# A change to a kernel

A Trainium2 kernel in Tile for eight cores. Each change is traced through the code before it is run; then its result is given, and at the end why.

## The inputs

From the reference program:

~~~python
kernel_name = 'mk_adaln_d1_jaxref_r8_c24b73'
~~~

The reference program's inputs, by name, type and shape, before any split over the cores:

~~~text
L0_attn_x: bfloat16 [4, 512, 256]
L0_attn_wq: bfloat16 [256, 256]
L0_attn_wk: bfloat16 [256, 256]
L0_attn_wv: bfloat16 [256, 256]
L0_attn_wo: bfloat16 [256, 256]
L0_ffn_gate_w: bfloat16 [32, 256]
L0_ffn_gate_up_proj: bfloat16 [32, 192, 256]
L0_ffn_down_proj: bfloat16 [32, 256, 96]
L0_ffn_shared_gate_w: bfloat16 [512, 256]
L0_ffn_shared_up_w: bfloat16 [512, 256]
L0_ffn_shared_down_w: bfloat16 [256, 512]
L0_ffn_shared_expert_gate_w: bfloat16 [1, 256]
L0_c: bfloat16 [4, 256]
L0_wmod: bfloat16 [256, 1536]
~~~

## The kernel

This version passes the check below.

~~~python
import concourse.bass as bass
import concourse.tile as tile
from concourse import mybir
from concourse.masks import make_identity
AF = mybir.ActivationFunctionType
ALU = mybir.AluOpType
AX = mybir.AxisListType
ET = mybir.EngineType
BF = mybir.dt.bfloat16
F32 = mybir.dt.float32
I32 = mybir.dt.int32
HEADROOM = 80.0
MAX_SPREAD = 148.0
FLAG_AT = 0.99
GROUPS = [list(range(8))]
def input_shard_spec():
    allc = ("core_a", "core_b", "hbm")
    return {
        "L0_attn_x": (("core_a", "core_b"), None, None),
        "L0_c": (("core_a", "core_b"), None),
        "L0_ffn_gate_up_proj": (allc, None, None),
        "L0_ffn_down_proj": (allc, None, None),
        "L0_ffn_shared_gate_w": (allc, None),
        "L0_ffn_shared_up_w": (allc, None),
        "L0_ffn_shared_down_w": (None, allc),
    }
def kernel(tc, ins, outs):
    nc = tc.nc
    x = ins["L0_attn_x"]
    wq, wk, wv, wo = (ins["L0_attn_w" + s] for s in "qkvo")
    gw = ins["L0_ffn_gate_w"]
    gu = ins["L0_ffn_gate_up_proj"]
    dn = ins["L0_ffn_down_proj"]
    sgw, suw, sdw = ins["L0_ffn_shared_gate_w"], ins["L0_ffn_shared_up_w"], ins["L0_ffn_shared_down_w"]
    segw = ins["L0_ffn_shared_expert_gate_w"]
    cin, wmod = ins["L0_c"], ins["L0_wmod"]
    out = outs[0]
    import contextlib
    with contextlib.ExitStack() as st:
        man = contextlib.ExitStack()
        man.enter_context(tc.manual_schedule(engines={ET.PE, ET.Activation, ET.DVE, ET.Pool}))
        cp = st.enter_context(tc.tile_pool(name="const", bufs=1))
        wp = st.enter_context(tc.tile_pool(name="work", bufs=2))
        pa = st.enter_context(tc.tile_pool(name="pacc", bufs=2, space=bass.MemoryType.PSUM))
        pt = st.enter_context(tc.tile_pool(name="ptp", bufs=2, space=bass.MemoryType.PSUM))
        pbig = contextlib.ExitStack()
        pb = pbig.enter_context(tc.tile_pool(name="pbig", bufs=2, space=bass.MemoryType.PSUM))
        def big(dt=F32):
            return pb.tile([128, 1024], dt, name="big", tag="big")
        def acc():
            return pa.tile([128, 512], F32, name="acc", tag="acc")
        def tp(shape, dt):
            return pt.tile(shape, dt, name="tp", tag="tp")
        x_sb = cp.tile([128, 4, 256], BF, name="x_sb")
        xv = x[0].rearrange("(t p) d -> p t d", p=128)
        nc.sync.dma_start(out=x_sb[:, 0:2], in_=xv[:, 0:2])
        nc.scalar.dma_start(out=x_sb[:, 2:4], in_=xv[:, 2:4])
        w_sb = {nm: cp.tile([128, 2, 256], BF, name="w_sb_" + nm) for nm in "kqvo"}
        def wload(eng, nm, w):
            eng.dma_start(out=w_sb[nm][:], in_=w.rearrange("(b p) i -> p b i", p=128))
        cT = cp.tile([128, 2], BF, name="cT")
        nc.scalar.dma_start(out=cT[:], in_=cin[0].rearrange("(k p) -> p k", p=128))
        wload(nc.sync, "k", wk)
        wload(nc.scalar, "q", wq)
        wm = cp.tile([128, 2, 1536], BF, name="wm")
        wmv = wmod.rearrange("(k p) j -> p k j", p=128)
        gu_sb = cp.tile([128, 6, 256], BF, name="gu_sb")
        nc.sync.dma_start(out=gu_sb[:], in_=gu.rearrange("e n d -> (e n) d").rearrange("(j p) d -> p j d", p=128))
        nc.sync.dma_start(out=wm[:, :, 0:512], in_=wmv[:, :, 0:512])
        nc.scalar.dma_start(out=wm[:, :, 512:1536], in_=wmv[:, :, 512:1536])
        wload(nc.sync, "v", wv)
        dn_sb = cp.tile([128, 4, 2, 96], BF, name="dn_sb")
        nc.sync.dma_start(out=dn_sb[:].rearrange("p e b f -> p (e b) f"),
                          in_=dn.rearrange("e n d -> (e n) d").rearrange("(j p) d -> p j d", p=128))
        sh_sb = cp.tile([128, 256], BF, name="sh_sb")
        nc.sync.dma_start(out=sh_sb[0:64], in_=sgw[:, :])
        nc.sync.dma_start(out=sh_sb[64:128], in_=suw[:, :])
        sd_sb = cp.tile([128, 2, 64], BF, name="sd_sb")
        nc.sync.dma_start(out=sd_sb[:], in_=sdw.rearrange("(b p) f -> p b f", p=128))
        gw_sb = cp.tile([33, 256], BF, name="gw_sb")
        nc.sync.dma_start(out=gw_sb[0:32], in_=gw[:, :])
        nc.sync.dma_start(out=gw_sb[32:33], in_=segw[:, :])
        wload(nc.sync, "o", wo)
        pid_sp = nc.sync.partition_id()
        own_sp = pid_sp % 2
        x_own = cp.tile([128, 2, 256], BF, name="x_own")
        nc.sync.dma_start(out=x_own[:], in_=x[0, bass.ds(own_sp * 256, 256), :].rearrange("(t p) d -> p t d", p=128))
        own_pe = nc.tensor.partition_id() % 2
        own_off = own_pe * 256
        wz = cp.tile([128, 512], BF, name="wz")
        ws = cp.tile([128, 1], F32, name="ws")
        wqT = cp.tile([128, 2, 16, 32], BF, name="wqT")
        wkT = cp.tile([128, 2, 16, 32], BF, name="wkT")
        identf = cp.tile([128, 128], F32, name="identf")
        ident = cp.tile([128, 128], BF, name="ident")
        mhalf = cp.tile([128, 4], F32, name="mhalf")
        ones16 = cp.tile([128, 1], F32, name="ones16")
        head = cp.tile([128, 1], F32, name="head")
        hmask = cp.tile([128, 4, 32], BF, name="hmask")
        bones = cp.tile([128, 80], F32, name="bones")
        bo4 = cp.tile([128, 4], F32, name="bo4")
        vaug = cp.tile([128, 4, 16, 17], BF, name="vaug")
        sel = cp.tile([33, 9, 128], BF, name="sel")
        modB = cp.tile([128, 6], F32, name="modB")
        gb = cp.tile([128, 256], F32, name="gb")
        gbr = cp.tile([128, 256], F32, name="gbr")
        gbm = cp.tile([128, 256], F32, name="gbm")
        gbn = cp.tile([128, 256], F32, name="gbn")
        screp = cp.tile([128, 2, 128], BF, name="screp")
        woT = cp.tile([128, 2, 256], BF, name="woT")
        gwf = cp.tile([33, 256], F32, name="gwf")
        gwT = cp.tile([128, 2, 33], F32, name="gwT")
        gs_sb = cp.tile([128, 4, 4, 128], BF, name="gs_sb")
        ds_sb = cp.tile([128, 4, 256], BF, name="ds_sb")
        mv = cp.tile([128, 4, 2], F32, name="mv")
        h_tok = cp.tile([128, 4, 256], BF, name="h_tok")
        rstd = cp.tile([128, 4], F32, name="rstd")
        vcp, acp, gcp = nc.vector.tensor_copy, nc.scalar.copy, nc.gpsimd.tensor_copy
        def warm(n, cols=512):
            p = pt.tile([128, 512], F32, name="tp", tag="tp")
            for _ in range(n):
                nc.tensor.matmul(p[:, 0:cols], wz[:, 0:128], wz[:, 0:cols], start=True, stop=True)
        nc.vector.memset(wz[:], 0.0)
        nc.scalar.activation(ws[:], wz[:, 0:1], AF.Tanh)
        make_identity(nc, identf[:])
        nc.gpsimd.memset(mhalf[:], -0.5)
        nc.gpsimd.memset(bones[:], 0.0)
        nc.gpsimd.memset(hmask[:], 0.0)
        warm(6)
        nc.vector.memset(wkT[:], 0.0)
        nc.vector.memset(wqT[:], 0.0)
        nc.vector.memset(sel[:], 0.0)
        qM = cp.tile([128, 2, 4, 4, 128], BF, name="qM")
        nc.vector.memset(qM[:, 1], 0.0)
        nc.gpsimd.memset(qM[:, 0, 2:4], 0.0)
        bst = [cp.tile([128, 6], F32, name=f"bst{i}") for i in range(4)]
        def bn(i):
            nc.vector.bn_stats(bst[i][:], x_sb[:, i, :])
        def aggr(i):
            nc.vector.bn_aggr(mv[:, i, :], bst[i][:])
        def rs(i):
            nc.vector.tensor_scalar(rstd[:, i:i + 2], mv[:, i:i + 2, 1], 1e-5, None, op0=ALU.add)
            nc.gpsimd.tensor_tensor(rstd[:, i:i + 2], rstd[:, i:i + 2], mhalf[:, 0:2], op=ALU.pow)
        def norm(i):
            nc.vector.tensor_scalar(h_tok[:, i, :], x_sb[:, i, :], mv[:, i, 0:1], rstd[:, i:i + 1],
                                    op0=ALU.subtract, op1=ALU.mult)
        def wtr(nm):
            p = tp([128, 2, 256], BF)
            for k in range(2):
                for b in range(2):
                    nc.tensor.transpose(p[:, k, b * 128:(b + 1) * 128], w_sb[nm][:, b, k * 128:(k + 1) * 128], ident[:])
            return p
        def wev(p, dst, padded, engs):
            for k in range(2):
                if padded:
                    engs[k](dst[:, k, :, 0:16], p[:, k, :].rearrange("p (h d) -> p h d", d=16))
                else:
                    engs[k](dst[:, k, :], p[:, k, :])
        bn(0)
        bn(1)
        vcp(ident[:], identf[:])
        aggr(0)
        aggr(1)
        bn(2)
        rs(0)
        bn(3)
        aggr(2)
        hc = cp.tile([128, 2], F32, name="hc")
        nc.vector.tensor_scalar(hc[:], cT[:], 0.5, None, op0=ALU.mult)
        aggr(3)
        thc = cp.tile([128, 2], F32, name="thc")
        nc.scalar.activation(thc[:], cT[:], AF.Tanh, scale=0.5)
        sc = cp.tile([128, 2], BF, name="sc")
        nc.vector.scalar_tensor_tensor(sc[:], thc[:], 1.0, hc[:], op0=ALU.add, op1=ALU.mult)
        rs(2)
        wev(wtr("k"), wkT, True, (acp, acp))
        nc.vector.tensor_reduce(ones16[:], identf[:, 16:128:32], axis=AX.X, op=ALU.add)
        nc.vector.tensor_reduce(bo4[:], identf[:].rearrange("p (g r) -> p g r", g=4)[:, :, 0:16], axis=AX.X, op=ALU.add)
        wev(wtr("q"), wqT, True, (acp, acp))
        norm(0)
        norm(1)
        modA = cp.tile([128, 4], F32, name="modA")
        pmA = tp([128, 4], F32)
        for q in range(2):
            for b in range(2):
                for k in range(2):
                    nc.tensor.matmul(pmA[:, 2 * q + b:2 * q + b + 1], wm[:, k, q * 256 + b * 128:q * 256 + b * 128 + 128],
                                     sc[:, k:k + 1], start=k == 0, stop=k == 1)
        vcp(modA[:, 0:2], pmA[:, 0:2])
        nc.vector.tensor_scalar(modA[:, 2:4], pmA[:, 2:4], 1.0, None, op0=ALU.add)
        norm(2)
        norm(3)
        nc.vector.tensor_scalar(head[:], ones16[:], HEADROOM, None, op0=ALU.mult)
        vcp(hmask[:, :, 16], bo4[:])
        vcp(bones[:].rearrange("p (b r) -> p b r", r=20)[:, :, 0:4], bo4[:].unsqueeze(1).to_broadcast([128, 4, 4]))
        mine = cp.tile([128, 3, 2, 2, 128], BF, name="mine")
        mine_ds = cp.tile([128, 1280], BF, name="mine_ds")
        every = cp.tile([128, 8, 3 * 512], BF, name="every")
        every_ds = cp.tile([128, 8, 1280], BF, name="every_ds")
        every_d = every_ds[:, :, 0:768]
        every_s = every_ds[:, :, 768:1280]
        def gutr(k):
            p = pa.tile([128, 768], BF, name="acc", tag="acc")
            for j in range(6):
                nc.tensor.transpose(p[:, j * 128:(j + 1) * 128], gu_sb[:, j, k * 128:(k + 1) * 128], ident[:])
            return p[:].rearrange("p (e g f c) -> p g f e c", e=4, g=2, f=3)
        def guev(p, k, g, cpy):
            cpy(mine[:, :, g, k, :].rearrange("p f (e c) -> p f e c", e=4), p[:, g])
        def spread(f, dst, src):
            with tc.collective(replica_groups=GROUPS, shared_outs=[dst[:]], sems=1, stream="w%d" % f) as cc:
                (recv,) = cc.sems
                inc = cc.remote_dma_broadcast_einops(dst[:], src, remote_sem=recv, repeat="R p f -> S p R f")
                cc.wait_inc(recv, inc, acquire=[dst[:]])
        hT = cp.tile([128, 2, 512], BF, name="hT")
        hp = [pb.tile([128, 512], BF, name="big", tag="big") for _ in range(2)]
        def htr(i):
            for k in range(2):
                nc.tensor.transpose(hp[k][:, i * 128:(i + 1) * 128], h_tok[:, i, k * 128:(k + 1) * 128], ident[:])
        wvT = cp.tile([128, 2, 256], BF, name="wvT")
        dcp = cp.tile([128, 2, 3, 4, 32], BF, name="dcp")
        gp0 = gutr(0)
        htr(0)
        htr(1)
        guev(gp0, 0, 0, acp)
        guev(gp0, 0, 1, acp)
        htr(2)
        htr(3)
        nc.vector.tensor_scalar(hT[:, 0, :], hp[0][:], modA[:, 2:3], modA[:, 0:1], op0=ALU.mult, op1=ALU.add)
        nc.scalar.activation(hT[:, 1, :], hp[1][:], AF.Identity, scale=modA[:, 3:4], bias=modA[:, 1:2])
        hold = {}
        pmS = cp.tile([128, 6], F32, name="pmS")
        def mod_a(qi):
            misc, q = hold["misc"], (3, 4, 2)[qi]
            for b in range(2):
                for k in range(2):
                    nc.tensor.matmul(misc[:, 2 * qi + b:2 * qi + b + 1], wm[:, k, q * 256 + b * 128:q * 256 + b * 128 + 128],
                                     sc[:, k:k + 1], start=k == 0, stop=k == 1)
        def mod_ev():
            vcp(pmS[:], hold["misc"][:, 0:6])
        def gwt_pe():
            p = hold["gwt"] = tp([128, 2, 33], F32)
            for k in range(2):
                nc.tensor.transpose(p[:, k, :], gwf[:, k * 128:(k + 1) * 128], identf[0:33, 0:33])
        def gwt_dve():
            vcp(gwT[:], hold["gwt"][:])
        def gb_pe():
            p = hold["gb"] = tp([128, 256], F32)
            for k in range(2):
                nc.tensor.matmul(p[:], screp[:, k, :], wm[:, k, 1280:1536], start=k == 0, stop=k == 1)
        def gb_act():
            acp(gbr[:], hold["gb"][:])
        def mod_dve():
            sg = cp.tile([128, 2], F32, name="sga")
            mg = cp.tile([128, 2], F32, name="mga")
            src = pmS[:, 4:6]
            nc.vector.tensor_scalar(sg[:], src, 0.0, 2.0, op0=ALU.is_ge, op1=ALU.mult)
            nc.vector.tensor_scalar(mg[:], src, 0.25, None, op0=ALU.max)
            vcp(modB[:, 0:2], pmS[:, 0:2])
            nc.vector.scalar_tensor_tensor(mg[:], src, -1.0, mg[:], op0=ALU.mult, op1=ALU.max)
            nc.vector.tensor_scalar(modB[:, 2:4], pmS[:, 2:4], 1.0, None, op0=ALU.add)
            nc.vector.scalar_tensor_tensor(modB[:, 4:6], sg[:], -1.0, mg[:], op0=ALU.add, op1=ALU.mult)
            for b in range(2):
                nc.vector.tensor_scalar(w_sb["o"][:, b, :], w_sb["o"][:, b, :], modB[:, 4 + b:5 + b], None, op0=ALU.mult)
        gp1 = gutr(1)
        pwv = wtr("v")
        guev(gp1, 1, 0, vcp)
        guev(gp1, 1, 1, vcp)
        wev(pwv, wvT, False, (vcp, vcp))
        nc.gpsimd.memset(vaug[:, :, :, 16:17], 1.0)
        spread(0, every, mine[:].rearrange("p f g k c -> p (f g k c)"))
        kT = cp.tile([128, 4, 512], BF, name="kT")
        qT = cp.tile([128, 4, 256], BF, name="qT")
        kab = cp.tile([128, 4], F32, name="kab")
        ksum = cp.tile([128, 4], F32, name="ksum")
        qab = cp.tile([128, 4, 256], BF, name="qab")
        ubd = cp.tile([128, 4, 128], BF, name="ubd")
        def kproj(b, p):
            for k in range(2):
                nc.tensor.matmul(p, wkT[:, k, 4 * b:4 * b + 4, :].rearrange("p h d -> p (h d)"), hT[:, k, :], start=k == 0, stop=k == 1)
        def kevac(b, p, on_act):
            if on_act:
                nc.scalar.activation(kT[:, b, :], p, AF.Identity, bias=ones16[:], accum_out=ksum[:, b:b + 1])
            else:
                nc.vector.tensor_scalar(kT[:, b, :], p, ones16[:], 0.0, op0=ALU.add, op1=ALU.add, accum_out=ksum[:, b:b + 1])
        def kmax_r(b):
            nc.vector.tensor_reduce(kab[:, b:b + 1], kT[:, b, :], axis=AX.X, op=ALU.max, apply_absolute_value=True)
        def kmax_u(b):
            nc.vector.tensor_scalar(ubd[:, b, :], hmask[:].rearrange("p g r -> p (g r)"), kab[:, b:b + 1], -1.0, op0=ALU.mult, op1=ALU.mult)
        def kmax(b):
            kmax_r(b)
            kmax_u(b)
        pq = {}
        def qproj(b, slot):
            for k in range(2):
                nc.tensor.matmul(pq[b], wqT[:, k, 4 * b:4 * b + 4, :].rearrange("p h d -> p (h d)"),
                                 hT[:, k, bass.ds(own_off, 256)], start=slot == 0 and k == 0, stop=k == 1, skip_group_check=True)
        def qabs(b, src, n=1):
            nc.scalar.activation(qab[:, b:b + n, :].rearrange("p b q -> p (b q)"), src, AF.Abs)
        def bound(b):
            nc.tensor.matmul(pq[b], ubd[:, b, :], qab[:, b, :], start=False, stop=True, skip_group_check=True)
        def vproj(i2):
            p = tp([128, 2, 256], F32)
            for j in range(2):
                i = 2 * i2 + j
                for k in range(2):
                    nc.tensor.matmul(p[:, j, :], hT[:, k, i * 128:(i + 1) * 128], wvT[:, k, :], start=k == 0, stop=k == 1)
            return p
        def vevac(i2, p, cpy):
            cpy(vaug[:, 2 * i2:2 * i2 + 2, :, 0:16], p[:].rearrange("p t (h d) -> p t h d", d=16))
        units = [(t, b, gp) for t in range(2) for b in range(4) for gp in range(2)]
        sbuf = {}
        pv = {}
        def masked(u):
            return u >= 4
        def qmask(t, b, cpy=gcp, gs=range(4)):
            for g in gs:
                cpy(qM[32 * g:32 * g + 32, t, b, g, :], qT[32 * g:32 * g + 32, b, t * 128:(t + 1) * 128])
        def scores(u, s):
            t, b, gp = units[u]
            for kt in range(4):
                if masked(u):
                    nc.tensor.matmul(s[:, kt * 256:(kt + 1) * 256], kT[:, b, kt * 128:(kt + 1) * 128],
                                     qM[:, t, b, 2 * gp:2 * gp + 2, :].rearrange("p g q -> p (g q)"), start=True, stop=True)
                    continue
                for j in range(2):
                    g = 2 * gp + j
                    nc.tensor.matmul(s[:, j * 512 + kt * 128:j * 512 + (kt + 1) * 128],
                                     kT[32 * g:32 * g + 32, b, kt * 128:(kt + 1) * 128],
                                     qT[32 * g:32 * g + 32, b, t * 128:(t + 1) * 128], start=True, stop=True)
        def weigh(u, s, pr):
            nc.scalar.activation(pr[:], s[:], AF.Exp)
        def values(u, pr):
            t, b, gp = units[u]
            for j in range(2):
                h = 4 * b + 2 * gp + j
                for kt in range(4):
                    o = kt * 256 + j * 128 if masked(u) else j * 512 + kt * 128
                    nc.tensor.matmul(pv[t][:, h * 17:h * 17 + 17], pr[:, o:o + 128], vaug[:, kt, h, :], start=kt == 0, stop=kt == 3)
        prs = {}
        def expo(u):
            prs[u] = wp.tile([128, 1024], BF, name="pr", bufs=10)
            weigh(u, sbuf[u], prs[u])
        def snext(u, busy=0):
            sbuf[u] = big()
            if busy:
                nc.tensor.matmul(sbuf[u][:, 0:busy], wz[:, 0:128], wz[:, 0:busy], start=True, stop=True)
            scores(u, sbuf[u])
        def dum(t):
            if t not in pv:
                pv[t] = acc()
            for _ in range(2):
                nc.tensor.matmul(pv[t][:, 272:512], wz[:, 0:128], wz[:, 0:240], start=True, stop=True)
        def val(u):
            if units[u][0] not in pv:
                pv[units[u][0]] = acc()
            values(u, prs[u])
        def unit(u):
            expo(u)
            if u + 2 < len(units):
                snext(u + 2)
            val(u)
        def qevac(b, on_act=False):
            if on_act:
                nc.scalar.activation(qT[:, b, :], pq[b], AF.Identity, bias=head[:])
            else:
                nc.vector.tensor_scalar(qT[:, b, :], pq[b], head[:], None, op0=ALU.add)
        bonesv = bones[:, 0:64].rearrange("p (b h) -> p b h", h=16)
        kbd = cp.tile([128, 4, 16], BF, name="kbd")
        kmean = cp.tile([128, 4], F32, name="kmean")
        nmx = cp.tile([16, 1], F32, name="nmx")
        bnd = cp.tile([1, 1], F32, name="bnd")
        flag = cp.tile([1, 1], I32, name="flag")
        def check_a(part):
            if part == 0:
                nc.vector.tensor_scalar(kmean[:], ksum[:], 0.0, None, op0=ALU.max)
                nc.vector.scalar_tensor_tensor(kmean[:], ksum[:], -1.0, kmean[:], op0=ALU.mult, op1=ALU.max)
            else:
                nc.vector.scalar_tensor_tensor(kmean[:], kmean[:], 1.0 / 512.0, kab[:], op0=ALU.mult, op1=ALU.add)
                nc.vector.scalar_tensor_tensor(kbd[:], bonesv, 1.0 / MAX_SPREAD, kmean[:].unsqueeze(2).to_broadcast([128, 4, 16]), op0=ALU.mult, op1=ALU.mult)
        def check_b():
            pc = hold["misc"]
            for b in range(4):
                nc.tensor.matmul(pc[0:16, 256:512], kbd[:, b], qab[:, b, :], start=b == 0, stop=b == 3)
        def check_m():
            nc.vector.tensor_reduce(nmx[:], hold["misc"][0:16, 256:512], axis=AX.X, op=ALU.max)
        def check_c():
            nc.tensor.transpose(hold["misc"][0:1, 16:32], nmx[:], identf[0:16, 0:16])
        def check_d():
            nc.vector.tensor_reduce(bnd[:], hold["misc"][0:1, 16:32], axis=AX.X, op=ALU.max)
            nc.vector.tensor_scalar(flag[:], bnd[:], FLAG_AT, None, op0=ALU.is_gt)
        def rest_a_pe():
            pd = hold["pd"] = tp([128, 768], BF)
            for f in range(3):
                for b in range(2):
                    nc.tensor.transpose(pd[:, f * 256 + b * 128:f * 256 + (b + 1) * 128], dcp[:, b, f].rearrange("p e c -> p (e c)"), ident[:])
        def rest_a_dve():
            vcp(mine_ds[:, 0:768], hold["pd"][:])
        def rest_b_pe():
            ps = hold["ps"] = tp([128, 512], BF)
            for k in range(2):
                nc.tensor.transpose(ps[:, k * 128:(k + 1) * 128], sh_sb[:, k * 128:(k + 1) * 128], ident[:])
            for b in range(2):
                for a in range(2):
                    nc.tensor.transpose(ps[64 * a:64 * a + 64, 256 + b * 128:256 + (b + 1) * 128], sd_sb[:, b, :], ident[:])
        def rest_b_dve():
            vcp(mine_ds[:, 768:1280], hold["ps"][:])
        def wo_pe():
            hold["wo"] = wtr("o")
        def wo_dve():
            wev(hold["wo"], woT, False, (vcp, vcp))
        def gate_b():
            nc.gpsimd.tensor_scalar(gbn[:], gbr[:], 0.0, 2.0, op0=ALU.is_ge, op1=ALU.mult)
            nc.gpsimd.tensor_scalar(gbn[:], gbn[:], -1.0, None, op0=ALU.add)
            nc.gpsimd.tensor_tensor(gbm[:], gbr[:], gbn[:], op=ALU.mult)
            nc.gpsimd.tensor_scalar(gbm[:], gbm[:], 0.25, None, op0=ALU.max)
            nc.gpsimd.tensor_tensor(gb[:], gbm[:], gbn[:], op=ALU.mult)
        for b in range(2):
            gcp(dcp[:, b], dn_sb[:, :, b, :].rearrange("p e (f c) -> p f e c", f=3))
        nc.gpsimd.tensor_copy(gwf[:], gw_sb[:])
        gcp(screp[:], sc[:].unsqueeze(2).to_broadcast([128, 2, 128]))
        def kp(b):
            pk = tp([128, 512], F32)
            kproj(b, pk[:])
            return pk
        pk0 = kp(0)
        q0 = acc()
        pq[0] = q0[:, 0:256]
        qproj(0, 0)
        pk1 = kp(1)
        q1 = acc()
        pq[1] = q1[:, 0:256]
        qproj(1, 0)
        kevac(0, pk0[:], True)
        qabs(0, pq[0])
        kmax(0)
        pk2 = kp(2)
        kevac(1, pk1[:], True)
        qabs(1, pq[1])
        bound(0)
        qevac(0)
        kmax(1)
        kevac(2, pk2[:], True)
        pv0_ = vproj(0)
        snext(0)
        snext(1)
        vevac(0, pv0_, acp)
        q2 = acc()
        pq[2], pq[3] = q2[:, 0:256], q2[:, 256:512]
        qproj(2, 0)
        qproj(3, 1)
        bound(1)
        pk3 = kp(3)
        kmax_r(2)
        qevac(1)
        kmax_u(2)
        expo(0)
        qabs(2, q2[:], 2)
        snext(2)
        kevac(3, pk3[:], False)
        bound(2)
        qevac(2)
        qmask(0, 2)
        qmask(1, 0)
        kmax_r(3)
        check_a(0)
        kmax_u(3)
        check_a(1)
        rest_a_pe()
        expo(1)
        snext(3)
        hold["misc"] = acc()
        pv1_ = vproj(1)
        for qi in range(3):
            mod_a(qi)
        bound(3)
        qevac(3)
        qmask(0, 3, vcp, (0, 1))
        qmask(0, 3, gcp, (2, 3))
        for b in range(1, 4):
            qmask(1, b)
        expo(2)
        snext(4)
        vevac(1, pv1_, vcp)
        check_b()
        check_m()
        expo(3)
        snext(5)
        check_c()
        check_d()
        expo(4)
        snext(6)
        expo(5)
        nmz = cp.tile([128, 2, 4, 4, 32], BF, name="nmz")
        keep = cp.tile([128, 1], F32, name="keep")
        fl = nc.values_load(flag[0:1, 0:1], engines=[ET.PE, ET.DVE, ET.Activation], skip_runtime_bounds_check_because="0/1 from is_gt, only compared")
        with tc.If(fl > 0), nc.allow_low_precision(reason="the row max may be rounded to bf16"):
            nc.vector.memset(nmz[:], 0.0)
            nc.vector.tensor_scalar(keep[:], ones16[:], -1.0, 1.0, op0=ALU.mult, op1=ALU.add)
            for t in range(2):
                for b in range(4):
                    for g in range(4):
                        s = sbuf[5 + g // 2][:, 512 * (g % 2):512 * (g % 2) + 512]
                        nc.tensor.matmul(s, qT[32 * g:32 * g + 16, b, t * 128:(t + 1) * 128], kT[32 * g:32 * g + 16, b, :], start=True, stop=True)
                        nc.vector.tensor_reduce(nmz[:, t, b, g, 16:17], s, axis=AX.X, op=ALU.max, negate=True)
            for t in range(2):
                for b in range(4):
                    s = sbuf[5 + b % 2][:, 0:128]
                    nc.tensor.matmul(s, nmz[:, t, b].rearrange("p g r -> p (g r)"), ident[:], start=True, stop=True)
                    nc.vector.scalar_tensor_tensor(qT[:, b, t * 128:(t + 1) * 128], qT[:, b, t * 128:(t + 1) * 128], keep[:], s,
                                                   op0=ALU.mult, op1=ALU.add)
            for t in range(2):
                for b in range(4):
                    if t or b > 1:
                        qmask(t, b, vcp)
            for u in range(6):
                scores(u, sbuf[6 - u % 2])
                weigh(u, sbuf[6 - u % 2], prs[u])
            scores(6, sbuf[6])
        gcp(sel[0:32, 0:8].rearrange("p r (e f) -> p (r e) f", f=32), ident[0:32, 0:32].unsqueeze(2).to_broadcast([32, 32, 32]))
        nc.gpsimd.memset(sel[32:33, 8], 1.0)
        def relayout(a):
            esv = every_s.rearrange("p (s a) f -> p a s f", a=2)
            gcp(gs_sb[:, :, :, 64 * a:64 * a + 64], esv[:, a, :, 0:256].rearrange("p s (c f) -> p s c f", f=64))
            gcp(ds_sb[64 * a:64 * a + 64], esv[64 * a:64 * a + 64, a, :, 256:512])
        x1 = [cp.tile([128, 256], F32, name=f"x1_{t}") for t in range(2)]
        state = [{}, {}]
        def wtile(t, shape, dt, nm):
            state[t][nm] = wp.tile(shape, dt, name=nm)
            return state[t][nm]
        def dve0(t):
            pvv = pv[t][:, 0:272].rearrange("p (h d) -> p h d", d=17)
            rz = wtile(t, [128, 16, 1], F32, "rz")
            nc.vector.reciprocal(rz[:], pvv[:, :, 16:17])
            at = wtile(t, [128, 16, 16], BF, "at")
            nc.vector.tensor_tensor(at[:], pvv[:, :, 0:16], rz[:].to_broadcast([128, 16, 16]), op=ALU.mult)
        def pe0(t):
            p = state[t]["p"] = tp([128, 2, 128], BF)
            for k in range(2):
                nc.tensor.transpose(p[:, k, :], state[t]["at"][:].rearrange("p h d -> p (h d)")[:, k * 128:(k + 1) * 128], ident[:])
        def dve1(t):
            vcp(wtile(t, [128, 2, 128], BF, "atT")[:], state[t]["p"][:])
        def pe1(t):
            p = state[t]["p"] = tp([128, 256], F32)
            for k in range(2):
                nc.tensor.matmul(p[:], state[t]["atT"][:, k, :], woT[:, k, :], start=k == 0, stop=k == 1)
        def dve2(t):
            nc.vector.tensor_tensor(x1[t][:], state[t]["p"][:], x_own[:, t, :], op=ALU.add)
            b6 = wtile(t, [128, 6], F32, "b6")
            mv2 = wtile(t, [128, 2], F32, "mv2")
            nc.vector.bn_stats(b6[:], x1[t][:])
            nc.vector.bn_aggr(mv2[:], b6[:])
            rs2 = wtile(t, [128, 1], F32, "rs2")
            nc.vector.tensor_scalar(rs2[:], mv2[:, 1:2], 1e-5, None, op0=ALU.add)
            nc.gpsimd.tensor_tensor(rs2[:], rs2[:], mhalf[:, 0:1], op=ALU.pow)
        def dve3(t):
            h2 = wtile(t, [128, 256], F32, "h2")
            nc.vector.tensor_scalar(h2[:], x1[t][:], state[t]["mv2"][:, 0:1], state[t]["rs2"][:], op0=ALU.subtract, op1=ALU.mult)
        def pe3(t):
            p = state[t]["p"] = tp([128, 2, 128], F32)
            for k in range(2):
                nc.tensor.transpose(p[:, k, :], state[t]["h2"][:, k * 128:(k + 1) * 128], identf[:])
        def dve4(t):
            p = state[t]["p"]
            h2T = wtile(t, [128, 2, 128], BF, "h2T")
            h2Tf = wtile(t, [128, 2, 128], F32, "h2Tf")
            for k in range(2):
                if t:
                    nc.scalar.activation(h2Tf[:, k, :], p[:, k, :], AF.Identity, scale=modB[:, 2 + k:3 + k], bias=modB[:, k:k + 1])
                else:
                    nc.vector.tensor_scalar(h2Tf[:, k, :], p[:, k, :], modB[:, 2 + k:3 + k], modB[:, k:k + 1], op0=ALU.mult, op1=ALU.add)
            (acp if t else vcp)(h2T[:], h2Tf[:])
        def pe4(t):
            pl = state[t]["p"] = tp([128, 33], F32)
            for k in range(2):
                nc.tensor.matmul(pl[:], state[t]["h2Tf"][:, k, :], gwT[:, k, :], start=k == 0, stop=k == 1)
        def dve5a(t):
            pl = state[t]["p"]
            m8 = wtile(t, [128, 8], F32, "m8")
            nc.vector.max(m8[:], pl[:, 0:32])
            nm = wtile(t, [128, 1], F32, "nm")
            nc.vector.tensor_scalar(nm[:], m8[:, 0:1], -0.5 if t else -1.0, None, op0=ALU.mult)
        def dve5b(t):
            pl, m8, nm = state[t]["p"], state[t]["m8"], state[t]["nm"]
            ex = wtile(t, [128, 32], F32, "ex")
            z = wtile(t, [128, 1], F32, "z")
            tg = wtile(t, [128, 1], F32, "tg")
            if t:
                nc.scalar.activation(ex[:], pl[:, 0:32], AF.Tanh, scale=0.5, bias=nm[:])
                dn1 = wtile(t, [128, 32], F32, "dn1")
                nc.vector.tensor_scalar(dn1[:], ex[:], -1.0, 1.0, op0=ALU.mult, op1=ALU.add)
                nc.vector.reciprocal(dn1[:], dn1[:])
                nc.vector.scalar_tensor_tensor(ex[:], ex[:], 1.0, dn1[:], op0=ALU.add, op1=ALU.mult, accum_out=z[:])
            else:
                nc.scalar.activation(ex[:], pl[:, 0:32], AF.Exp, bias=nm[:], accum_out=z[:])
            nc.scalar.activation(tg[:], pl[:, 32:33], AF.Tanh, scale=0.5)
            em = wtile(t, [128, 32], F32, "em")
            s4 = wtile(t, [128, 1], F32, "s4")
            nc.vector.scalar_tensor_tensor(em[:], pl[:, 0:32], m8[:, 3:4], ex[:], op0=ALU.is_ge, op1=ALU.mult, accum_out=s4[:])
            den = wtile(t, [128, 1], F32, "den")
            nc.vector.tensor_scalar(den[:], z[:], 1e-20, s4[:], op0=ALU.mult, op1=ALU.add)
            nc.vector.reciprocal(den[:], den[:])
            cb = wtile(t, [128, 33], BF, "cb")
            nc.vector.tensor_scalar(cb[:, 32:33], tg[:], 1.0, 0.5, op0=ALU.add, op1=ALU.mult)
            nc.vector.tensor_scalar(cb[:, 0:32], em[:], den[:], None, op0=ALU.mult)
        def pe5(t):
            p = state[t]["p"] = tp([33, 128], BF)
            nc.tensor.transpose(p[:], state[t]["cb"][:], ident[:])
        def dve6(t):
            vcp(wtile(t, [33, 128], BF, "cbT")[:], state[t]["p"][:])
        def w_pe(t, c):
            if "wt" not in state[t]:
                wtile(t, [128, 9, 128], BF, "wt")
            r0, n = 4 * c, (4, 4, 1)[c]
            p = state[t]["wp", c] = tp([128, n, 128], F32)
            for r in range(n):
                nc.tensor.matmul(p[:, r, :], sel[:, r0 + r, :], state[t]["cbT"][:], start=True, stop=True)
        def w_ev(t, c):
            r0, n = 4 * c, (4, 4, 1)[c]
            acp(state[t]["wt"][:, r0:r0 + n, :], state[t]["wp", c][:])
        gus, hhs = {}, {}
        y = {}
        def gate_up(t, gi):
            f, half = gi // 2, gi % 2
            h2T = state[t]["h2T"]
            gus[t, gi] = [pm.tile([128, 512], F32, name="gu", tag="gu") for _ in range(2)]
            for g in range(2):
                s = gus[t, gi][g]
                for r4 in range(4):
                    for k in range(2):
                        if gi < 6:
                            lw = every[:, half * 4 + r4, f * 512 + (2 * g + k) * 128:f * 512 + (2 * g + k + 1) * 128]
                        else:
                            lw = gs_sb[:, r4, 2 * k + g, :]
                        nc.tensor.matmul(s[:, r4 * 128:(r4 + 1) * 128], lw, h2T[:, k, :], start=k == 0, stop=k == 1)
        aas, bbs = {}, {}
        def silu(t, gi):
            aas[t, gi] = wp.tile([128, 512], BF, name="aa", bufs=3)
            nc.scalar.activation(aas[t, gi][:], gus[t, gi][0][:], AF.Silu)
        def glu_b(t, gi):
            bbs[t, gi] = wp.tile([128, 512], BF, name="bb", bufs=3)
            nc.vector.tensor_tensor(bbs[t, gi][:], aas[t, gi][:], gus[t, gi][1][:], op=ALU.mult)
        def glu_h(t, gi):
            half = gi % 2
            wt = state[t]["wt"]
            hh = wp.tile([128, 4, 128], BF, name="hh", bufs=3)
            wsl = wt[:, half * 4:half * 4 + 4, :] if gi < 6 else wt[:, 8:9, :].to_broadcast([128, 4, 128])
            nc.vector.tensor_tensor(hh[:], bbs[t, gi][:].rearrange("p (r q) -> p r q", r=4), wsl, op=ALU.mult)
            hhs[t, gi] = hh
        def down(t, gi):
            f, half = gi // 2, gi % 2
            if t not in y:
                y[t] = acc()
            for r4 in range(4):
                rw = every_d[:, half * 4 + r4, f * 256:(f + 1) * 256] if gi < 6 else ds_sb[:, r4, :]
                nc.tensor.matmul(y[t][:, 0:256], hhs[t, gi][:, r4, :], rw, start=(gi == 0 and r4 == 0), stop=(gi == 6 and r4 == 3))
        def finish(t):
            yo = wp.tile([128, 256], F32, name="yo")
            nc.vector.tensor_tensor(yo[:], y[t][:, 0:256], gb[:], op=ALU.mult)
            om = cp.tile([128, 256], BF, name=f"om{t}")
            nc.vector.tensor_tensor(om[:], yo[:], x1[t][:], op=ALU.add)
            oe = cp.tile([128, 8, 256], BF, name=f"oe{t}")
            with tc.collective(replica_groups=GROUPS, shared_outs=[oe[:]], sems=1, stream="o%d" % t) as cc:
                (recv,) = cc.sems
                inc = cc.remote_dma_broadcast_einops(oe[:], om[:], remote_sem=recv, repeat="R p f -> S p R f")
                cc.wait_inc(recv, inc, acquire=[oe[:]])
            nc.sync.dma_start(out=out.rearrange("b s d -> (b s) d").rearrange("(r a p) d -> a p r d", r=8, a=2, p=128)[t], in_=oe[:])
        def run(t, *fs):
            for f in fs:
                f(t)
        snext(7)
        expo(6)
        mod_ev()
        mod_dve()
        rest_a_dve()
        for u in range(3):
            val(u)
        snext(8)
        expo(7)
        for u in range(3, 6):
            val(u)
        rest_b_pe()
        rest_b_dve()
        spread(1, every_ds, mine_ds[:])
        snext(9)
        expo(8)
        val(6)
        val(7)
        dve0(0)
        gwt_pe()
        gwt_dve()
        wo_pe()
        snext(10)
        expo(9)
        wo_dve()
        snext(11)
        expo(10)
        run(0, pe0, dve1, pe1, dve2, dve3)
        snext(12)
        expo(11)
        val(8)
        val(9)
        snext(13)
        expo(12)
        run(0, pe3, dve4)
        val(10)
        snext(14)
        expo(13)
        val(11)
        run(0, pe4, dve5a)
        snext(15)
        expo(14)
        dve5b(0)
        val(12)
        val(13)
        expo(15)
        pbig.close()
        pm = st.enter_context(tc.tile_pool(name="pmoe", bufs=4, space=bass.MemoryType.PSUM, reuse_waits="tile"))
        gate_up(0, 0)
        run(0, pe5, dve6)
        val(14)
        val(15)
        relayout(0)
        silu(0, 0)
        gate_up(0, 1)
        w_pe(0, 0)
        w_ev(0, 0)
        w_pe(0, 1)
        w_ev(0, 1)
        silu(0, 1)
        dve0(1)
        glu_b(0, 0)
        glu_h(0, 0)
        run(1, pe0, dve1)
        w_pe(0, 2)
        w_ev(0, 2)
        gb_pe()
        gb_act()
        gate_b()
        G = [(t, g) for t in range(2) for g in range(7)]
        chain = {0: (pe1, dve2), 1: (dve3, pe3, dve4), 2: (pe4, dve5a), 3: (dve5b,), 4: (pe5, dve6),
                 5: (lambda t: w_pe(t, 0), lambda t: w_ev(t, 0), lambda t: w_pe(t, 1), lambda t: w_ev(t, 1)),
                 6: (lambda t: w_pe(t, 2), lambda t: w_ev(t, 2))}
        for i, (t, g) in enumerate(G):
            if i + 2 < len(G):
                gate_up(*G[i + 2])
                silu(*G[i + 2])
            if i + 1 < len(G):
                glu_b(*G[i + 1])
                if i != 6:
                    glu_h(*G[i + 1])
            down(t, g)
            run(1, *chain.get(i, ()))
            if i == 6:
                glu_h(*G[i + 1])
            if i == 1:
                relayout(1)
            if g == 6:
                finish(t)
        man.close()
~~~

## The check

Each version is built for the chip and then run in the instruction-level simulator with its race detector on. The run must end, and the outputs must be finite and agree with the reference within bounds. A version can fail by a data race, a semaphore race, a deadlock, NaN or inf, wrong values, a read of memory that it has not written, or a refusal by the build. The simulator fills memory that was never written with NaN and refuses most reads of bytes that still belong to an earlier tile. Tile gives a tile its slot at its first write; tiles of one tag take their slots in the order in which the code first writes them, while other ready work may be reordered; a deadlock over slots is found when the kernel is built.

## Change 1, to the kernel above

~~~diff
--- before.py
+++ after.py
@@ -686,32 +686,31 @@
         val(6)
         val(7)
         dve0(0)
-        gwt_pe()
-        gwt_dve()
-        wo_pe()
         snext(10)
         expo(9)
+        wo_pe()
         wo_dve()
         snext(11)
         expo(10)
-        run(0, pe0, dve1, pe1, dve2, dve3)
+        run(0, pe0, dve1)
+        val(8)
         snext(12)
         expo(11)
-        val(8)
+        run(0, pe1, dve2, dve3)
         val(9)
         snext(13)
         expo(12)
-        run(0, pe3, dve4)
         val(10)
+        gwt_pe()
+        gwt_dve()
         snext(14)
         expo(13)
+        run(0, pe3, dve4)
         val(11)
-        run(0, pe4, dve5a)
         snext(15)
         expo(14)
-        dve5b(0)
         val(12)
-        val(13)
+        run(0, pe4, dve5a, dve5b)
         expo(15)
         pbig.close()
         pm = st.enter_context(tc.tile_pool(name="pmoe", bufs=4, space=bass.MemoryType.PSUM, reuse_waits="tile"))
~~~

### Trace

1. There is one hunk, inside the schedule after `dve0(0)`.
   - `gwt_pe()`, `gwt_dve()` move from before `snext(10)` to after `val(10)`: tag `tp`, SBUF `gwT`.
   - `wo_pe()` moves past `expo(9)`, next to `wo_dve()`: tag `tp`, `woT`.
   - `run(0, pe0, dve1, pe1, dve2, dve3)` is split, with `val(8)`, `snext(12)` and `expo(11)` between the halves.
   - `val(8)` moves up; `val(9)` now follows `run(0, pe1, dve2, dve3)`.
   - `run(0, pe3, dve4)` moves after `expo(13)`.
   - `pe4, dve5a` joins `dve5b` after `val(12)`.
   - The lines `val(12)`, `val(13)` become `val(12)` alone. The header says 32 lines become 31.

2. Does `gwT` still arrive before its reader? The reader is `gwT[:, k, :]` in `pe4`. The new order is `gwt_pe`, `gwt_dve`, `pe3`, `dve4`, `pe4`. `vcp(gwT[:], hold["gwt"][:])` is still ahead of it, and `gwf` was filled by Pool long before. This closes.

3. Does `woT` arrive before `pe1`? The sequence is `wo_pe`, `wo_dve`, `pe0`, `dve1`, `pe1`. `w_sb["o"]` was scaled in `mod_dve`, earlier still. `wev(hold["wo"], woT, ...)` closes it.

4. Can the `tp` slots (two buffers) lock? First writes in the hunk come in this order: wo, pe0, pe1, gwt, pe3, pe4, then pe5 after the hunk.
   - wo is read by `wo_dve` before pe0 is written; pe0 is read by `dve1` before pe1; pe1 by `dve2` before gwt; gwt by `gwt_dve` before pe3.
   - pe3 is read by `dve4` before pe4, whose last readers are in `dve5b`, ahead of pe5.
   - Every evacuation is written before the next tile of the tag, so no slot waits on a later reader.

5. Do the `big` slots and the `pr` tiles hold up? `snext(12)` reuses the slot of unit 10, whose `expo(10)` precedes it; `snext(15)` follows `expo(13)`. `pr` has 10 buffers: tile 10 takes the slot of tile 0, tile 15 that of tile 5, and `val(0)` to `val(5)` ran earlier. `val(8)` reads `prs[8]` from `expo(8)`, and `val(12)` reads `prs[12]` from `expo(12)`; both were issued earlier in program order. No cycle appears.

6. Do the `acc` slots hold up? From q0 on, the order is q0, q1, q2, misc, pv[0], pv[1], y[0], y[1]. pv[1] is first written at `val(8)` and needs misc's turn (or an equivalent slot) to end; misc's last reads are `check_d` and `mod_ev`, both earlier. y[0] follows `dve0(0)`, pv[0]'s last reader. This closes too.

7. Which units reach `values` now? Unhunked lines give 0 to 5, 6, 7. The hunk gives 8, 9, 10, 11, 12. After `pbig.close()` the code has `val(14)` and `val(15)`. Is unit 13 written anywhere else? `val` is called only by `unit` and by these lines, and `unit` is never called. So `val(13)` is gone while `expo(13)` still fills `prs[13]`.

8. What does unit 13 own? `units[13]` is t=1, b=2, gp=1. In `values`, `h = 4 * b + 2 * gp + j` gives h=10 and 11. The destinations are `pv[1][:, 170:187]` and `pv[1][:, 187:204]`, fp32 columns 170 to 203, bytes 680 to 815 of the partition. Neighbouring units 12 and 14 write columns 136:170 and 204:238, which leave the gap untouched.

9. Does another writer fill the gap? `dum`, which writes columns 272:512, is never called and would miss it anyway. A matmul's `start` does not supply data: the Trainium skill's PSUM page says `first_mm` clears bits over the bank, not data. So those 34 columns have no write in pv[1].

10. Is the gap read? `dve0(1)` takes `pvv = pv[t][:, 0:272]`. `nc.vector.reciprocal(rz[:], pvv[:, :, 16:17])` reads columns 186 and 203 among others, and the multiply reads the remaining columns of heads 10 and 11. The call is unconditional, after `silu(0, 1)`.

11. What would lie there? The `acc` slots were used earlier by 768-element bf16 tiles (bytes 0:1536) and by q tiles, so the bytes hold an earlier tile's data. The check refuses such a read before any finite wrong value can reach `x1[1]` and the output.

12. Forecast: steps 2 to 6 find the reordering sound. The dropped `val(13)` leaves heads 10 and 11 of the second token tile unwritten on every schedule, and the reciprocal in `dve0(1)` reads them first. The expected failure is a read of bytes pv[1] never wrote; wrong attention values would be the result only if that read were let through.

Verdict before the run: it reads memory that it has not written, or goes out of bounds (chance of passing: 2 in 100).

### Result

The version read memory that it had not written, or went out of bounds.

~~~text
concourse.bass_interp.WorkerFailure: Worker process crashed during simulation: 2 (exit code 1), 3 (exit code 1), 4 (exit code 1), 5 (exit code 1), 7 (exit code 1), 8 (exit code 1)
Worker 2 raised RuntimeError: Attempt to read data for psum tensor acc_805 (id: 37) accessed memory that's potentially conflicting with
- acc_328 (line 51, id: 13)
(The other workers' errors are in this exception's `raised`, and on stderr.)
~~~

## Trying a fix

Steps 7 to 10 already found this: the hunk drops `val(13)`, so columns 170:204 of pv[1] are never written and `dve0(1)` reads them. The message fits: acc_805 is likely pv[1], and acc_328, allocated at line 51 inside `acc()`, likely an earlier tile whose bytes remain there.

~~~diff
--- before.py
+++ after.py
@@ -712,4 +712,5 @@
         val(12)
         run(0, pe4, dve5a, dve5b)
+        val(13)
         expo(15)
         pbig.close()
~~~

With `val(13)` restored after `expo(13)`, heads 10 and 11 of pv[1] are written before `dve0(1)` reads them, and all sixteen units reach `values`. No tile is added: `prs[13]` is already filled and pv[1] is open, so slot turns stay as traced. The remaining risk is a second fault in the reordered chain that the early stop hid, such as two engines' accesses to one tile, which Tile's own waits should cover. Chance of passing: 93 in 100.

The patched version passed the check.

The passing run confirms that the missing unit was the fault and shows no second fault in the simulator; the patched version was not run on a chip. The patch cures the fault: the 34 columns now receive their values. The change's reordering stays whole, with `val(13)` now after `run(0, pe4, dve5a, dve5b)`. The printed calls pass all sixteen units to `values`, so no other place needs mending. Nothing said in the try proves false.

## Why change 1 failed

The rule is the check's own: bytes that an earlier tile wrote, and that the present tile has not, still belong to the earlier tile, and most reads of them, such as the one in `dve0(1)`, are refused. Before the change, `val(12)` and `val(13)` stood together, and units 8 to 15 filled all 272 columns before `dve0(1)`. On a chip (not run) heads 10 and 11 of that token tile would be computed from stale PSUM, and the attention result would be wrong.

The trace in hindsight. The forecast was right, and by the right cause. Step 7 decided it, by counting which units reach `values`; steps 8 to 10 hold and turned that into an unconditional read of unwritten columns. Step 11 left open which earlier tile owned the bytes. Line 51 is the `return` in `acc()`, so it was not one of the bf16 tiles of `gutr`; `q1` is likely, since with two alternating slots it shares one with `misc` and `pv[1]`, and `misc` leaves the gap alone. The reorderings of steps 2 to 6 stay in the patched version, whose run met no deadlock.

To carry over. When a change reshuffles a hand-unrolled schedule, list every unit index that is produced and every one that is consumed. For a dropped one, compute the columns it owned and find the reader that spans them.
